# A change to a kernel

A Trainium2 kernel in raw Bass. Each change is traced through the code before it is run; then its result is given, and at the end why.

## The inputs

From the reference program:

~~~python
kernel_name = 'mk_flamingo_gated_d4_seqx_r8_d970b9'
~~~

The reference program's inputs, by name, type and shape:

~~~text
x: float32 [4, 256, 256]
ctx_512: float32 [4, 256, 64]
g_xattn: float32 [4]
g_ffn: float32 [4]
L0_xattn_Wq: float32 [64, 64]
L0_xattn_Wk: float32 [64, 64]
L0_xattn_gamma_raw: float32 []
L0_ffn_gate_w: float32 [16, 256]
L0_ffn_w13: float32 [16, 352, 256]
L0_ffn_w2: float32 [16, 256, 176]
L0_ffn_sw13: float32 [704, 256]
L0_ffn_sw2: float32 [256, 352]
L1_xattn_Wq: float32 [2048, 256]
L1_xattn_w_kc_q: float32 [16, 128, 192]
L1_xattn_w_kc_kv: float32 [16, 128, 64]
L1_xattn_W_qr: float32 [16, 192, 64]
L1_xattn_W_kr: float32 [16, 64, 64]
L1_xattn_Wo: float32 [256, 2048]
L1_ffn_w1: float32 [704, 256]
L1_ffn_w2: float32 [704, 256]
L1_ffn_w3: float32 [256, 704]
L2_xattn_Wc: float32 [256, 256]
L2_xattn_bc: float32 [256]
L2_ffn_W_base: float32 [256, 256]
L2_ffn_b_base: float32 [256]
L2_ffn_W_router: float32 [8, 256]
L2_ffn_A_w: float32 [8, 8, 256]
L2_ffn_B_w: float32 [8, 256, 8]
L3_xattn_Wq: float32 [256, 256]
L3_xattn_Wkv_expand: float32 [512, 64]
L3_xattn_Wout: float32 [256, 256]
L3_ffn_Wr: float32 [256, 8]
L3_ffn_br: float32 [8]
L3_ffn_Wd: float32 [8, 256, 16]
L3_ffn_bd: float32 [8, 16]
L3_ffn_Wu: float32 [8, 16, 256]
L3_ffn_bu: float32 [8, 256]
~~~

## The kernel

This version passes the check below. Parts that the changes do not touch are left out, as marked.

~~~python
from contextlib import ExitStack
import concourse.bass as bass
from concourse import mybir
F32 = mybir.dt.float32
BF16 = mybir.dt.bfloat16
ACT = mybir.ActivationFunctionType
ALU = mybir.AluOpType
AX = mybir.AxisListType.X
P = 128
NB = 4
S = 256
D = 256
TILES = NB * S // P
NH = 16
DC = 64
TOPK = int(S * 0.3)
E0, I0, K0 = 16, 176, 6
F0 = E0 * I0 + 2 * I0
CH0 = -(-F0 // P)
PAIRS0 = -(-CH0 // 2)
# ... lines 21 to 28 left out
ROUNDS = 2 * NB
PAIRS = NH // 2
ITEMS = ROUNDS * PAIRS
FOLD_AT = 3
ROUNDS_AT = {1: (0, 1), 2: (2, 3), 3: (4, 5), 4: (6,), 5: (7,), 6: (8,), 7: (9,)}
GRAPH_AT = 9
TURN_AT = 11
PHASES = ["moe", "latent", "ternary", "late"]
FILLS = {
    "moe": {0: 7, 1: 6, 2: 7, 3: 6, 4: 7, 5: 6, 6: 1},
# ... lines 39 to 44 left out
def normalised():
    order = []
    for b in range(NB):
        order += [("graph", b), ("moe", b)]
    order += [("latent", b) for b in range(NB)] + [("ternary", b) for b in range(NB)] + [("late", 0)]
    for n in range(ROUNDS + 1):
        if n + 1 < ROUNDS:
            order.append(("late", n + 1))
        if n:
            order.append(("job", n))
    return order
NORMALISED = normalised()
def after_moe(b):
    return NORMALISED.index(("moe", b + 1) if b + 1 < NB else ("latent", 0))
PAIRS1 = NH // 2
ITEMS1 = NB * PAIRS1
# ... lines 61 to 67 stand in the diff
        if n < ITEMS1:
            order.append((4, "t", n // PAIRS1, n % PAIRS1))
        if 1 <= n <= ITEMS1:
            order.append((6, "o", (n - 1) // PAIRS1, (n - 1) % PAIRS1))
        if n + 2 < ITEMS1:
            order.append((2 * (n % 2), "s", (n + 2) // PAIRS1, (n + 2) % PAIRS1))
        if n % PAIRS1 == TURN1_AT and n // PAIRS1 + 1 < NB:
            order.append((6, "turn", n // PAIRS1 + 1, 0))
        if n + Q_AHEAD < ITEMS1:
            order.append((6, "q", (n + Q_AHEAD) // PAIRS1, n % PAIRS1))
        if n >= 2 and (n - 2) % PAIRS1 == 0:
            order.append((7, "y", (n - 2) // PAIRS1, 0))
    return order
# ... lines 81 to 83 left out
def late_fills():
    order = [(0, "s", 0, 0), (2, "s", 0, 1)]
    for n in range(ITEMS + 1):
        r, p = n // PAIRS, n % PAIRS
        ahead = r + 1 < ROUNDS
        if n + 2 < ITEMS:
            order.append((2 * (n % 2), "s", (n + 2) // PAIRS, (n + 2) % PAIRS))
        if p == 0 and ahead:
            order.append((7, "turn", r + 1, 0))
        if p == 1 and r:
            order.append((7, "den", r - 1, 0))
        if p == 2 and ahead and causal(r + 1):
            order.append((7, "q", r + 1, 0))
        if p == 3 and ahead and causal(r + 1):
            order.append((7, "k", r + 1, 0))
        if p == 5 and r:
            order.append((7, "job_turn", r, 0))
        if p == 6 and r:
            order.append((7, "job_down", r, 0))
        if n < ITEMS:
            order += [(4, "t", r, p), (5, "tb", r, p)]
        if n and (n - 1) % 4 == 3:
            order.append((6, "o", (n - 1) // PAIRS, (n - 1) % PAIRS // 4))
        if p == 1 and r > 1:
            order.append((7, "job_mixed", r - 1, 0))
        if p == 2 and r:
            order.append((7, "y", r - 1, 0))
        if p == 3 and r > 1:
            order.append((7, "job_y", r - 1, 0))
        if p == 4 and ahead and causal(r + 1):
            order.append((7, "v", r + 1, 0))
        if p == 7:
            order.append((7, "den_turn", r, 0))
# ... lines 117 to 134 stand in the diff
            for bank, what, b, k in latent_fills() if phase == "latent" else late_fills():
                banks[bank].append((phase, what, b, k))
        else:
            for bank, n in FILLS[phase].items():
                banks[bank] += [(phase, b, k) for b in range(NB) for k in range(n)]
    return banks
BANK_FILLS = all_fills()
def fills_before(phase, bank):
    for n, key in enumerate(BANK_FILLS[bank]):
# ... lines 144 to 148 left out
def fill_at(phase, what, b, k=0):
    for bank, keys in BANK_FILLS.items():
        if (phase, what, b, k) in keys:
            return bank, keys.index((phase, what, b, k)) + 1
    raise KeyError((phase, what, b, k))
def build(nc, a, out):
    with ExitStack() as ctx:
# ... lines 156 to 159 left out
        PS = ctx.enter_context(nc.psum_tensor("PS", [P, 8, 512], F32))
# ... lines 161 to 169 left out
        ident = sb("ident", [P, P])
        identb = sb("identb", [P, P], BF16)
        ones = sb("ones", [P, P])
        gates = sb("gates", [P, 9])
        TG = sb("TG", [P, 9])
        CA = sb("CA", [P, 4])
        ctxT = sb("ctxT", [DC + 1, NB * S])
        W_g = sb("W_g", [P, 2, F0])
        W_u = sb("W_u", [P, 2, F0])
        W_d = sb("W_d", [P, CH0, D])
        W_r = sb("W_r", [P, 2, E0])
        sel_e = sb("sel_e", [P, F0], BF16)
# ... lines 182 to 196 left out
        NW = sb("NW", [P, 2, NH * DC])
        PM = sb("PM", [P, NH // 2, D])
        ropeN = sb("ropeN", [P, 2, 2, DC])
        VV = sb("VV", [P, TILES, 2 * DC])
# ... lines 201 to 217 left out
        FG = NH // 4
# ... lines 219 to 233 left out
        fold_b = sb("fold_b", [96, 4, 2, DC])
        fold_c = sb("fold_c", [P, 4, DC])
        wqk0 = sb("wqk0", [DC, 2, DC])
        qk0 = areas(W_d_flat, 0)(DC, 2, NB * S)
        mlp_w = sb("mlp_w", [P, 4 * H1 + CH1 * D])
        cut = areas(mlp_w, 0)
        sim = [cut(P, 2, S) for _ in range(NB)]
# ... lines 241 to 272 left out
        QM = [cut(P, 2, 2, S) for _ in range(2)]
# ... lines 274 to 285 left out
        ctxN = sb("ctxN", [P, TILES, DC])
        ctxNs = sb("ctxNs", [P, TILES, DC])
        r1, r2 = sb("r1", [P, 2 * DC]), sb("r2", [P, 2 * DC])
        filled = [sem(f"bank_filled{k}") for k in range(8)]
        drained = [sem(f"bank_drained{k}") for k in range(8)]
        consts_set = sem("consts_set")
        ident_ready = sem("ident_ready")
        context_loaded = sem("context_loaded")
        first_loaded = sem("first_loaded")
        fold_loaded = [sem(f"fold_loaded{n}") for n in range(2)]
        down_loaded = sem("down_loaded")
        router_loaded = sem("router_loaded")
        sel_loaded = sem("sel_loaded")
# ... lines 299 to 305 left out
        gates_ready = sem("gates_ready")
        qk_filled, qk_copied = sem("qk_filled"), sem("qk_copied")
        sim_filled, sim_scaled, sg_ready = sem("sim_filled"), sem("sim_scaled"), sem("sg_ready")
# ... lines 309 to 325 left out
        def next_no(phase, b):
            return NORMALISED.index((phase, 0)) + b + 1
        N_FIRST = 3
        @block.sync
        def _(sp):
            xv = a["x"].rearrange("(t p) d -> p t d", p=P)
            sp.dma_start(wqk0[:, :, :], a["wqk0"]).then_inc(context_loaded, 16)
            sp.dma_start(ctxT[0:DC, :], a["ctxT"]).then_inc(context_loaded, 16)
            sp.dma_start(ident[:, :], a["ident"]).then_inc(first_loaded, 16)
            sp.dma_start(gates[:, :], a["gates"]).then_inc(first_loaded, 16)
            sp.dma_start(X[:, :, :], xv).then_inc(first_loaded, 16)
            def fold_group(n):
# ... lines 338 to 364 stand in the diff
            sp.dma_start(w3[:, 0:full, :], a["w3T"][0:full * P, :].rearrange("(c p) d -> p c d", p=P)) \
                .then_inc(mlp_loaded, 16)
            sp.dma_start(w3[0:H1 - full * P, full, :], a["w3T"][full * P:H1, :]).then_inc(mlp_loaded, 16)
            sp.wait_ge(filled[6], fill("moe", 6, NB - 1, 0))
            for dst, name in ((half_rows, "half_rows"), (KG, "keys_2"), (VG, "values_2"), (wo_2, "wo_2"),
# ... lines 370 to 373 left out
                sp.dma_start(dst, a[name]).then_inc(late_loaded, 16)
            ov = out.rearrange("(t p) d -> p t d", p=P)
            for b in range(NB):
                bank, value = fill_at("late", "job_y", NB + 1 + b)
                sp.wait_ge(drained[bank], value)
                sp.dma_start(ov[:, 2 * b:2 * b + 2, :], X[:, 2 * b:2 * b + 2, :]).then_inc(stored, 16)
            sp.wait_ge(stored, 16 * NB)
        LATE = 16 * 19
        @block.gpsimd
        def _(pool):
# ... lines 384 to 396 left out
            for b in range(NB):
# ... lines 398 to 402 left out
                for e in range(2):
                    pool.tensor_tensor(VV[:, own, e * DC:(e + 1) * DC], halves[0], halves[1], ALU.add) \
# ... lines 405 to 408 left out
            def prepare(phase):
                def body(b, p, nb):
                    rstd(next_no(phase, b))
                return body
            for b in range(NB):
                rstd(next_no("latent", b))
            pool.wait_ge(filled[6], fill("moe", 6, NB - 1, 0))
# ... lines 416 to 418 left out
            for k, (w, c) in enumerate(((w12[:, 0:2, :], 0), (w12[:, 2:4, :], 1), (w3[:, 0:5, :], 2),
# ... lines 420 to 428 left out
                pool.tensor_tensor(wf, wf, less[0:parts, 0:n], ALU.subtract).then_inc(ternary_ready, 1)
                pool.wait_ge(ternary_ready, 3 * k + 3)
            pairs(pool, prepare("ternary"))
            for n in range(NORMALISED.index(("late", 1)), len(NORMALISED)):
# ... lines 433 to 451 stand in the diff
                    act.wait_ge(masked, b)
                act.activation(sg, sim[b], ACT.Tanh, scale=0.5).then_inc(sg_ready, 1)
            def evacuate(phase, what, b, k, *copies):
                bank, value = fill_at(phase, what, b, k)
                act.wait_ge(filled[bank], value)
                for dst, src in copies:
# ... lines 458 to 476 stand in the diff
                for i in range(2):
                    last = act.activation(EX[:, i, :], PS[:, 7, i * E0:(i + 1) * E0], ACT.Exp,
                                          bias=NMAX[:, i:i + 1], accum_out=Z[:, i:i + 1])
                last.then_inc(drained[7], 1)
                for c in range(PAIRS0):
                    g = c % 2
                    act.wait_ge(filled[g], fill("moe", g, b, c // 2))
                    if c >= 2:
                        act.wait_ge(drained[g], fill("moe", g, b, c // 2 - 1))
                    else:
                        act.wait_ge(drained[g], fill("moe", g, b, -1))
                    if c == PAIRS0 - 1:
                        act.activation(tanh_g[0:F0 % P, g, 0:S], PS[0:F0 % P, g, 0:S], ACT.Tanh, scale=0.5) \
                            .then_inc(tanh_ready, 1)
                    else:
                        act.activation(tanh_g[:, g, :], PS[:, g, :], ACT.Tanh, scale=0.5) \
                            .then_inc(tanh_ready, 1)
                    if c == 1:
                        evacuate("moe", "combine", b, 0, (CT[p][:, :], PS[:, 7, 0:P].bitcast(BF16)))
# ... lines 496 to 503 stand in the diff
                bank, _ = fill_at("latent", "kr", j)
                evacuate("latent", "kr", j, 0, (KR[:, 2 * j * S:(2 * j + 2) * S], PS[:, bank, :]))
            def query_out(m):
                b, i = m // PAIRS1, m % PAIRS1
                bank, _ = fill_at("latent", "q", b, i)
                evacuate("latent", "q", b, i, (qT1[:, m % (2 * PAIRS1), :], PS[:, bank, 0:S]))
            def latent_turned(b):
                bank, value = fill_at("latent", "turn", b)
                xt_out(value, (b + 1) % 2, bank)
            def exponents(n):
                act.wait_ge(row_max, n + 1)
                if n >= 2:
                    bank, value = fill_at("latent", "t", (n - 2) // PAIRS1, (n - 2) % PAIRS1)
# ... lines 517 to 525 left out
            def turned_out(n):
                if n >= 2:
                    bank, value = fill_at("latent", "o", (n - 2) // PAIRS1, (n - 2) % PAIRS1)
                    act.wait_ge(filled[bank], value)
                evacuate("latent", "t", n // PAIRS1, n % PAIRS1,
                         (PT[:, n % 2, :].rearrange("p (e s) -> p e s", e=2), PS[:, 4:6, :]))
            def outputs_out(n):
                evacuate("latent", "o", n // PAIRS1, n % PAIRS1, (OT1[:, n % 2, :], PS[:, 6, 0:S]))
# ... lines 534 to 555 left out
            def ternary(b, p, nb):
                for k in range(CH1):
# ... lines 558 to 563 left out
                    act.activation(tanh_g[0:m, k % 2, 0:S], PS[0:m, k % 3, 0:S], ACT.Tanh, scale=0.5) \
# ... lines 565 to 567 left out
            def masked_out(r, source):
                for e in range(2):
                    last = act.activation(QM[r % 2][:, e, :, :], source, ACT.Copy, scale=half_rows[:, e:e + 1])
                return last
            def late_queries(r):
                what = "q" if causal(r) else "turn"
# ... lines 574 to 658 left out
        def _(dve):
# ... lines 660 to 665 left out
            def start(at_):
                done[0], done[1] = at_, 0
# ... lines 668 to 681 left out
            def stats(b):
                link(dve.bn_stats(BN[:, 0, :], X[:, b * 2, :]))
                link(dve.bn_stats(BN[:, 1, :], X[:, b * 2 + 1, :]))
                part()
                dve.bn_aggr(MV[:, 0, :], BN[:, 0, :])
                dve.bn_aggr(MV[:, 1, :], BN[:, 1, :]).then_inc(mv_ready, 1)
            def normalise(n, b, used, bank=7):
                dve.wait_ge(rstd_ready, n + 1)
                if used is not None:
                    dve.wait_ge(filled[bank], used)
                for i in range(2):
                    last = dve.tensor_scalar(XN[:, i, :], X[:, b * 2 + i, :], MV[:, i, 0:1], RS[:, i:i + 1],
                                             ALU.subtract, ALU.mult)
                last.then_inc(xn_ready, 1)
# ... lines 696 to 701 left out
            for dst, value in ((neg_half[:, :], -0.5), (eps[:, :], 1e-5), (ones[:, :], 1.0),
                               (ctxT[DC:DC + 1, :], 1.0), (SC[:, :, :], LOW), (LG[:, :, :], LOW), (CM[:, :, :], 0.5),
                               (HW[:, :, :], 0.0), (WT[:, :], 0.0), (C3[:, :, :], 0.0)):
                last = dve.memset(dst, value)
            last.then_inc(consts_set, 1)
            rounds = (TOPK - 1) // 8
            def graph_round(b, r):
                if r == 0:
                    dve.wait_ge(sim_scaled, b + 1)
                cur = sim[b] if r == 0 else work
                for i in range(2):
                    last = dve.max(g8[:, i, :], cur[:, i, :])
                link(last)
                if r < rounds:
                    for i in range(2):
                        last = dve.match_replace(work[:, i, :], g8[:, i, :], cur[:, i, :], LOW)
                    link(last)
            def graph_mask(b):
# ... lines 720 to 722 left out
                for i in range(2):
                    last = dve.scalar_tensor_tensor(AM[:, i, :], sim[b][:, i, :], g8[:, i, kth:kth + 1],
                                                    sg[:, i, :], ALU.is_ge, ALU.mult)
                last.then_inc(masked, 1)
                dve.wait_ge(masked, b + 1)
            def graph_norm(b):
                n = NORMALISED.index(("graph", b))
                normalise(n, b, fill_at("moe", "turn", b - 2)[1] if b else None)
                dve.wait_ge(xn_ready, n + 1)
# ... lines 732 to 738 stand in the diff
                dve.wait_ge(drained[bank], value)
                xb = X[:, 2 * b:2 * b + 2, :]
# ... lines 741 to 748 stand in the diff
            link(dve.tensor_scalar(CA[:, 3:4], TG[:, 8:9], 0.125, 0.125, ALU.mult, ALU.add))
            link(dve.tensor_tensor(CA[:, 1:2], CA[:, 3:4], TG[:, 0:1], ALU.mult))
# ... lines 751 to 759 stand in the diff
            dve.wait_ge(consts_set, 1)
            def weight_sums():
                dve.wait_ge(mlp_loaded, 16 * 3)
                link(dve.memset(absum[:, :], 0.0))
                for k, w in enumerate((w12[:, 0:2, :], w12[:, 2:4, :], w3[:, 0:5, :])):
# ... lines 765 to 768 left out
            def thresholds():
                bank, value = fill_at("moe", "abs", 0)
                dve.wait_ge(filled[bank], value)
                dve.tensor_copy(mean_w[:, :], PS[:, bank, 0:4]).then_inc(drained[bank], 1)
                dve.wait_ge(drained[bank], value)
                link(dve.tensor_tensor(mean_w[:, 2:3], mean_w[:, 2:3], mean_w[:, 3:4], ALU.add))
# ... lines 775 to 780 stand in the diff
                dve.tensor_reduce(NMAX[:, :], PS[:, 7, 0:2 * E0].rearrange("p (a e) -> p a e", a=2), AX, ALU.max,
                                  negate=True).then_inc(nmax_ready, 1)
                dve.wait_ge(drained[bank], value)
                link(dve.reciprocal(RZ[:, :], Z[:, :]))
                for i in range(2):
# ... lines 786 to 807 left out
                for c in range(PAIRS0):
                    g, m, n = c % 2, P, 512
                    if c == PAIRS0 - 1:
                        m, n = F0 % P, S
                    dve.wait_ge(tanh_ready, b * PAIRS0 + c + 1)
                    dve.scalar_tensor_tensor(gated[0:m, 0:n], tanh_g[0:m, g, 0:n], 1.0, PS[0:m, g, 0:n],
                                             ALU.add, ALU.mult).then_inc(drained[g], 1)
                    dve.wait_ge(drained[g], fill("moe", g, b, c // 2))
                    dve.wait_ge(filled[2 + g], fill("moe", 2 + g, b, c // 2))
                    dve.tensor_tensor(hidden[0:m, 0:n], gated[0:m, 0:n], PS[0:m, 2 + g, 0:n], ALU.mult) \
                        .then_inc(drained[2 + g], 1)
                    dve.wait_ge(drained[2 + g], fill("moe", 2 + g, b, c // 2))
                    dve.wait_ge(filled[4 + g], fill("moe", 4 + g, b, c // 2))
                    if c >= 2:
                        dve.wait_ge(h_used, b * (PAIRS0 - 1) + c - 1)
                    dve.tensor_tensor(H[0:m, g, :, :].rearrange("p a s -> p (a s)")[:, 0:n], hidden[0:m, 0:n],
                                      PS[0:m, 4 + g, 0:n], ALU.mult).then_inc(drained[4 + g], 1)
                    if b + 1 < NB:
                        if c == 0:
                            stats(b + 1)
                        for r in ROUNDS_AT.get(c, ()):
                            graph_round(b + 1, r)
                        if c == 4:
                            graph_norm(b + 1)
# ... lines 832 to 837 left out
                            weight_sums()
                        if c == GRAPH_AT - 1:
                            thresholds()
                    if c == GRAPH_AT - 1:
                        stats((b + 1) % NB)
# ... lines 843 to 848 stand in the diff
                start(v_total[0])
            def sequence_end():
                v_total[0] = done[0] + done[1]
                start(v_total[0])
            def output(phase, b, gate):
# ... lines 854 to 860 left out
            def latent_maximum(n):
                bank = 2 * (n % 2)
                dve.wait_ge(filled[bank], fill_at("latent", "s", n // PAIRS1, n % PAIRS1)[1])
                dve.tensor_reduce(NM1[:, n % 2, :], PS[:, bank:bank + 2, :].rearrange("p e (i s) -> p (e i) s", i=2),
                                  AX, ALU.max, negate=True).then_inc(row_max, 1)
            def latent_scale(n):
                bank = 2 * (n % 2)
                dve.wait_ge(drained[bank], fill_at("latent", "s", n // PAIRS1, n % PAIRS1)[1])
                link(dve.reciprocal(DEN1[:, n % 2, :], DEN1[:, n % 2, :]))
# ... lines 870 to 883 stand in the diff
                b, p = n // PAIRS1, n % PAIRS1
                if n + 2 < ITEMS1:
                    latent_maximum(n + 2)
                    if p == TURN1_AT - 2 and b + 1 < NB:
                        stats((b + 2) % NB)
                    if p == TURN1_AT - 1 and b + 1 < NB:
                        latent_next(b + 1)
                    latent_scale(n + 2)
                if n >= PAIRS1 and p == 1:
                    output("latent", b - 1, TG[:, 1:2])
            sequence_end()
            def ternary(b, p, nb):
                dve.wait_ge(filled[6], fill("ternary", 6, b, -1))
                for k in range(CH1):
                    if k == 1:
                        stats(nb)
                    if k == 3:
                        normalise(next_no("ternary", b), nb, fill("ternary", 7, b, -1))
# ... lines 902 to 913 left out
            def late_norm(r):
                n = NORMALISED.index(("late", r))
                if r == 1:
                    used = fills_before("late", 7)
                else:
                    used = fill_at("late", "job_turn" if r > 2 else "turn", r - 2 if r > 2 else 1)[1]
                normalise(n, r % NB, used)
            def late_bias(r):
                dve.wait_ge(xn_ready, NORMALISED.index(("late", r)) + 1)
                add_bias(r, bc_2, TG[:, 2:3])
# ... lines 924 to 941 left out
            def inverses(r):
                bank, value = fill_at("late", "s", r, PAIRS - 1)
                dve.wait_ge(drained[bank], value)
                if r:
                    at_, turned = fill_at("late", "den_turn", r - 1)
                    dve.wait_ge(filled[at_], turned)
                dve.reciprocal(DENL[:, r % 2, :], DENL[:, r % 2, :]).then_inc(inverse_ready, 1)
            def divide(r):
                bank, value = fill_at("late", "den", r)
                dve.wait_ge(filled[bank], value)
                for c in range(2):
                    at_, turned = fill_at("late", "o", r, c)
                    dve.wait_ge(drained[at_], turned)
                dve.tensor_tensor(ON, OTR, PS[:, bank, :].rearrange("p (c s) -> p c s", c=2), ALU.mult) \
                    .then_inc(drained[bank], 1)
            def job_norm(r):
                n = NORMALISED.index(("job", r))
                what, at_ = ("turn", r + 1) if r + 1 < ROUNDS else ("job_turn", r - 1)
# ... lines 960 to 963 left out
            def job_down(r):
                kind, _ = job(r)
# ... lines 966 to 979 left out
            def job_choice(r):
                kind, _ = job(r)
# ... lines 982 to 1000 left out
            def job_weights(r):
                kind, _ = job(r)
# ... lines 1003 to 1020 left out
            def job_output(r):
# ... lines 1022 to 1025 left out
                dve.scalar_tensor_tensor(xb, PS[:, bank, :].rearrange("p (a d) -> p a d", a=2),
                                         TG[:, 6:7] if kind == "lora" else TG[:, 7:8], xb,
                                         ALU.mult, ALU.add).then_inc(drained[bank], 1)
                dve.wait_ge(drained[bank], value)
            def mixed(r):
                output("late", r, TG[:, 3:4] if causal(r) else TG[:, 2:3])
            sequence()
            late_maximum(0)
            stats(1)
            late_maximum(1)
            late_norm(1)
            add_bias(0, bc_2, TG[:, 2:3])
            late_bias(1)
            for n in range(ITEMS):
# ... lines 1040 to 1054 left out
                if p == 3 and r:
                    stats(job(r)[1])
                if p == 4 and r:
                    job_norm(r)
                if p == 5:
                    if r and job(r)[0] == "lora":
                        job_bias(r)
                    if r + 2 < ROUNDS:
                        stats((r + 2) % NB)
# ... lines 1064 to 1075 left out
            stats(NB - 1)
# ... lines 1077 to 1082 left out
        @block.tensor
        def _(pe):
            mm = pe.matmul
            pe.wait_ge(consts_set, 1)
            for k in range(8):
# ... lines 1088 to 1104 stand in the diff
                return bank
            def fold(n, k):
# ... lines 1107 to 1133 stand in the diff
                                            AM[:, i, m * P:(m + 1) * P], ident[:, :])
                last.then_inc(filled[bank], 1)
            def turn(n, drain):
                pe.wait_ge(xn_ready, n + 1)
                pe.wait_ge(drained[7], drain)
                for c in range(2):
                    for i in range(2):
                        last = pe.transpose(PS[:, 7, c * S + i * P:c * S + (i + 1) * P],
                                            XN[:, i, c * P:(c + 1) * P], ident[:, :])
# ... lines 1143 to 1153 stand in the diff
            for b in range(NB):
                p = b % 2
                begin("moe", "router", b)
                for i in range(2):
                    for c in range(2):
                        last = mm(PS[:, 7, i * E0:(i + 1) * E0], XT[p][:, c, i * P:(i + 1) * P], W_r[:, c, :],
                                  start=c == 0, stop=c == 1)
                last.then_inc(filled[7], 1)
                def chunks(c):
                    for f in range(2 * c, min(2 * c + 2, CH0)):
                        yield f, f % 2, f * P, min(P, F0 - f * P)
                def up(c):
                    for first, w in ((0, W_g), (2, W_u)):
                        k = first + c % 2
                        free("moe", k, b, c // 2)
                        for f, e, f0, m in chunks(c):
                            for d in range(2):
                                last = mm(PS[0:m, k, e * S:(e + 1) * S], w[:, d, f0:f0 + m], XT[p][:, d, :],
                                          start=d == 0, stop=d == 1)
                        last.then_inc(filled[k], 1)
                def weights(c):
                    k = 4 + c % 2
                    free("moe", k, b, c // 2)
                    if b == 0 and c == 0:
                        pe.wait_ge(sel_loaded, 16)
                    for f, e, f0, m in chunks(c):
                        last = mm(PS[0:m, k, e * S:(e + 1) * S], sel_e[:, f0:f0 + m], CT[p][:, :],
                                  start=True, stop=True)
                    last.then_inc(filled[k], 1)
                def down(c):
                    k = 4 + c % 2
                    pe.wait_ge(drained[k], fill("moe", k, b, c // 2))
                    if c == 0:
                        pe.wait_ge(down_loaded, 16 * 2)
                        free("moe", 6, b, 0)
                    for f, e, f0, m in chunks(c):
                        for i in range(2):
                            last = mm(PS[:, 6, i * D:(i + 1) * D], H[0:m, c % 2, e, i * P:(i + 1) * P],
                                      W_d[0:m, f, :], start=f == 0 and i == 0, stop=f == CH0 - 1,
                                      skip_group_check=True)
                    last.then_inc(h_used if c < PAIRS0 - 1 else filled[6], 1)
                for c in range(PAIRS0):
# ... lines 1196 to 1198 left out
                    if c == 1:
                        pe.wait_ge(comb_ready, b + 1)
                        begin("moe", "combine", b)
                        turned_w = PS[:, 7, 0:P].bitcast(BF16)
                        for i in range(2):
                            last = pe.transpose(turned_w[:, i * P:(i + 1) * P], C3[:, i, :], identb[:, :])
                        last.then_inc(filled[7], 1)
                        bank, value = fill_at("moe", "combine", b)
                        pe.wait_ge(drained[bank], value)
                    if c >= 1:
# ... lines 1209 to 1216 stand in the diff
                        pe.wait_ge(abs_ready, 1)
                        bank = begin("moe", "abs", 0)
                        mm(PS[:, bank, 0:4], ones[:, :], absum[:, :], start=True, stop=True) \
                            .then_inc(filled[bank], 1)
                    if c == TURN_AT:
                        turn(after_moe(b), fill_at("moe", "turn", b)[1] - 1)
                weights(PAIRS0 - 1)
                down(PAIRS0 - 2)
                down(PAIRS0 - 1)
            def latent_keys(j):
                if j == 0:
                    pe.wait_ge(kv_ready, 3 * NB)
                bank = begin("latent", "kr", j)
                for t in range(4):
                    last = pe.transpose(PS[:, bank, t * P:(t + 1) * P], VV[:, 4 * j + t, :], ident[:, :])
                last.then_inc(filled[bank], 1)
            def latent_turn(b):
                pe.wait_ge(xn_ready, next_no("latent", b) + 1)
                bank = begin("latent", "turn", b)
                for c in range(2):
                    for i in range(2):
                        last = pe.transpose(PS[:, bank, c * S + i * P:c * S + (i + 1) * P],
                                            XN[:, i, c * P:(c + 1) * P], ident[:, :])
                last.then_inc(filled[bank], 1)
            def latent_query(m):
                b, i = m // PAIRS1, m % PAIRS1
                if i == 0:
                    at_, turned = fill_at("latent", "turn", b - 1) if b else fill_at("moe", "turn", NB - 1)
                    pe.wait_ge(drained[at_], turned)
                bank = begin("latent", "q", b, i)
                for c in range(2):
                    last = mm(PS[:, bank, 0:S], NW[:, c, i * P:(i + 1) * P], XT[b % 2][:, c, :],
                              start=c == 0, stop=c == 1)
                last.then_inc(filled[bank], 1)
            def latent_scores(n):
                b, i = n // PAIRS1, n % PAIRS1
                if i == 0 and b % 2 == 0:
                    at_, keys = fill_at("latent", "kr", b // 2)
                    pe.wait_ge(drained[at_], keys)
                at_, query = fill_at("latent", "q", b, i)
                pe.wait_ge(drained[at_], query)
                bank = begin("latent", "s", b, i)
                for t in range(2):
                    for e in range(2):
                        rows = slice(e * DC, (e + 1) * DC)
                        last = mm(PS[:, bank + e, t * S:(t + 1) * S],
# ... lines 1263 to 1265 left out
            def latent_turned(n):
                pe.wait_ge(probs_scaled, n + 1)
                bank = begin("latent", "t", n // PAIRS1, n % PAIRS1)
                if n == 0:
                    at_, query = fill_at("latent", "q", 0, PAIRS1 - 1)
                    pe.wait_ge(drained[at_], query)
                for e in range(2):
                    for t in range(2):
                        for i in range(2):
                            col = (2 * e + i) * S + t * P
                            last = pe.transpose(PS[:, bank + e, t * S + i * P:t * S + (i + 1) * P],
                                                PR[:, n % 2, col:col + P], ident[:, :])
                last.then_inc(filled[bank], 1)
            def latent_values(n):
                b = n // PAIRS1
                at_, turned = fill_at("latent", "t", b, n % PAIRS1)
                pe.wait_ge(drained[at_], turned)
                bank = begin("latent", "o", b, n % PAIRS1)
                for t in range(2):
                    for e in range(2):
                        last = mm(PS[e * DC:(e + 1) * DC, bank, 0:S], VV[:, 2 * b + t, 0:DC],
# ... lines 1287 to 1289 left out
            def latent_output(n):
                b, i = n // PAIRS1, n % PAIRS1
                at_, values = fill_at("latent", "o", b, i)
                pe.wait_ge(drained[at_], values)
                bank, _ = fill_at("latent", "y", b)
# ... lines 1295 to 1301 left out
            for bank in (1, 3, 5):
                pe.wait_ge(drained[bank], fills_before("latent", bank))
# ... lines 1304 to 1357 left out
            def late_scores(n):
# ... lines 1359 to 1362 left out
                elif p == 0:
                    for what in ("q", "k") if causal(r) else ("turn",):
                        at_, value = fill_at("late", what, r)
                        pe.wait_ge(drained[at_], value)
# ... lines 1367 to 1381 left out
            def late_turned(n):
                r, p = n // PAIRS, n % PAIRS
                at_, value = fill_at("late", "s", r, p)
                pe.wait_ge(drained[at_], value)
# ... lines 1386 to 1397 left out
            def late_values(n):
                r, p = n // PAIRS, n % PAIRS
                c, e, tiles = heads_of(p)
                for half_ in ("t", "tb"):
                    at_, value = fill_at("late", half_, r, p)
                    pe.wait_ge(drained[at_], value)
                if p == 0 and causal(r):
                    at_, value = fill_at("late", "v", r)
                    pe.wait_ge(drained[at_], value)
                if p % 4 == 0:
                    begin("late", "o", r, c)
                for t in range(2):
                    q0 = P if causal(r) and t == 1 else 0
                    for x, j in enumerate(tiles):
# ... lines 1412 to 1414 left out
                        else:
                            at_ = h // 4 * 48 + 16 - 16 * e
# ... lines 1417 to 1424 left out
            def late_query(r):
                at_, value = fill_at("late", "turn", r)
                pe.wait_ge(drained[at_], value)
# ... lines 1428 to 1453 left out
            def denominators(r):
                at_, value = fill_at("late", "den_turn", r)
                pe.wait_ge(drained[at_], value)
# ... lines 1457 to 1460 left out
            def late_output(r):
                at_, value = fill_at("late", "den", r)
                pe.wait_ge(drained[at_], value)
# ... lines 1464 to 1472 left out
            def job_down(r):
                lora = job(r)[0] == "lora"
                at_, value = fill_at("late", "job_turn", r)
                pe.wait_ge(drained[at_], value)
# ... lines 1477 to 1484 left out
            def job_mixed(r):
                kind, _ = job(r)
# ... lines 1487 to 1493 left out
            def job_y(r):
                lora = job(r)[0] == "lora"
                at_, value = fill_at("late", "job_mixed", r)
                pe.wait_ge(drained[at_], value)
# ... lines 1498 to 1550 left out
def kernel(**inputs):
# ... lines 1552 to 1565 left out
    gates = np.concatenate([g["g_xattn"], g["g_ffn"], g["L0_xattn_gamma_raw"].reshape(1)])
# ... lines 1567 to 1581 left out
    arrays["wkq1T"] = groups(g["L1_xattn_w_kc_q"]).reshape(4, 4, P, 2, 96).transpose(0, 4, 3, 1, 2)
    arrays["wqr1T"] = groups(g["L1_xattn_W_qr"]).transpose(0, 3, 1, 2)
    arrays["wkr1T"] = groups(g["L1_xattn_W_kr"]).transpose(0, 3, 1, 2)
    arrays["wkv1"] = groups(g["L1_xattn_w_kc_kv"]).transpose(0, 2, 1, 3)
# ... lines 1586 to 1606 left out
    scale = np.zeros((P, 2), f32)
# ... lines 1608 to 1642 left out
~~~

## The check

Each version is built for the chip and then run in the instruction-level simulator with its race detector on. The run must end, and the outputs must be finite and agree with the reference within bounds. A version can fail by a data race, a semaphore race, a deadlock, NaN or inf, wrong values, a read of memory that it has not written, or a refusal by the build. The simulator fills memory that was never written with NaN and refuses most reads of bytes that still belong to an earlier tile.

## Change 1, to the kernel above

~~~diff
--- before.py
+++ after.py
@@ -61,7 +61,7 @@
 Q_AHEAD = PAIRS1
 TURN1_AT = 4
 def latent_fills():
-    order = [(6, "kr", 0, 0), (4, "q", 0, 0), (5, "q", 0, 1), (0, "s", 0, 0), (4, "q", 0, 2), (5, "q", 0, 3),
+    order = [(7, "kr", 0, 0), (4, "q", 0, 0), (5, "q", 0, 1), (0, "s", 0, 0), (4, "q", 0, 2), (5, "q", 0, 3),
              (2, "s", 0, 1), (7, "turn", 0, 0), (6, "kr", 1, 0)]
     order += [(4 + i % 2, "q", 0, i) for i in range(4, PAIRS1)]
     for n in range(ITEMS1 + 2):
@@ -117,18 +117,27 @@
     order += [(7, "den", ROUNDS - 1, 0), (7, "job_mixed", ROUNDS - 1, 0), (7, "job_y", ROUNDS - 1, 0), (7, "y", ROUNDS - 1, 0)]
     order += [(7, "job_" + step, ROUNDS, 0) for step in ("turn", "down", "mixed", "y")]
     return order
+START_FOLDS = [(0, 0), (0, 1), (0, 2), (0, 3), (1, 0), (1, 3), (1, 1), (1, 2), (2, 0), (2, 3)]
+LATER_FOLDS = [(2, 1), (2, 2), (3, 0), (3, 3), (3, 1), (3, 2)]
+def fold_phase(n, k):
+    return "begin" if (n, k) in START_FOLDS else "moe"
+def graph_phase(b):
+    return "moe" if b else "begin"
 def moe_fills():
-    order = [("fold", 0, k) for k in range(3)] + [("graph", 0, 0), ("fold", 0, 3), ("turn", -1, 0)]
+    order = [("turn", -1, 0)]
     for b in range(NB):
         order += [("router", b, 0), ("combine", b, 0)]
         if b + 1 < NB:
-            order += [("fold", b + 1, k) for k in range(4)] + [("graph", b + 1, 0)]
+            order += [("fold", n, k) for n, k in (LATER_FOLDS if b == 0 else ())] + [("graph", b + 1, 0)]
         else:
             order.append(("abs", 0, 0))
         order.append(("turn", b, 0))
     return [("moe",) + key for key in order]
 def all_fills():
     banks = {k: ["start"] for k in range(8)}
+    for m, (n, k) in enumerate(START_FOLDS):
+        banks[7 - m % 2].append(("begin", "fold", n, k))
+    banks[5].append(("begin", "graph", 0, 0))
     banks[7] += moe_fills()
     for phase in PHASES:
         if phase in ("latent", "late"):
@@ -338,27 +347,31 @@
                 for dst, name in zip(fold_w[n % 2], ("wq1", "wkq1T", "wqr1T", "wkr1T", "wkv1", "wo1T")):
                     sp.dma_start(dst, a[name][n]).then_inc(fold_loaded[n % 2], 16)
             fold_group(0)
+            fold_group(1)
             sp.dma_start(W_r[:, :, :], a["w_r0"]).then_inc(router_loaded, 16)
-            for k in range(3):
+            def expert_slice(k):
                 cols = slice(k * SLICE0, (k + 1) * SLICE0 if k < 2 else F0)
                 sp.dma_start(W_g[:, :, cols], a["w_g0"][:, :, cols]).then_inc(expert_loaded[k], 16)
                 sp.dma_start(W_u[:, :, cols], a["w_u0"][:, :, cols]).then_inc(expert_loaded[k], 16)
-                if k == 0:
-                    sp.dma_start(sel_e[:, :], a["sel_e"]).then_inc(sel_loaded, 16)
-                    sp.wait_ge(sim_filled, NB)
-                    full = F0 // P
-                    sp.dma_start(W_d[:, 0:full, :], a["w_d0"][0:full * P, :].rearrange("(c p) d -> p c d", p=P)) \
-                        .then_inc(down_loaded, 16)
-                    sp.dma_start(W_d[0:F0 - full * P, full, :], a["w_d0"][full * P:F0, :]) \
-                        .then_inc(down_loaded, 16)
-            fold_group(1)
+            expert_slice(0)
+            bank, value = fill_at("begin", "fold", 0, 3)
+            sp.wait_ge(filled[bank], value)
+            fold_group(2)
+            sp.dma_start(sel_e[:, :], a["sel_e"]).then_inc(sel_loaded, 16)
+            sp.wait_ge(sim_filled, NB)
+            full = F0 // P
+            sp.dma_start(W_d[:, 0:full, :], a["w_d0"][0:full * P, :].rearrange("(c p) d -> p c d", p=P)) \
+                .then_inc(down_loaded, 16)
+            sp.dma_start(W_d[0:F0 - full * P, full, :], a["w_d0"][full * P:F0, :]).then_inc(down_loaded, 16)
+            expert_slice(1)
+            bank, value = fill_at("begin", "fold", 1, 2)
+            sp.wait_ge(filled[bank], value)
+            fold_group(3)
+            expert_slice(2)
             sp.dma_start(ctxN[:, :, :], a["ctx"].rearrange("(t p) d -> p t d", p=P)).then_inc(rope_loaded, 16)
             sp.dma_start(ctxNs[:, :, :], a["ctx_swapped"].rearrange("(t p) d -> p t d", p=P)) \
                 .then_inc(rope_loaded, 16)
             sp.dma_start(ropeN[:, :, :, :], a["ropeN"]).then_inc(rope_loaded, 16)
-            for n in range(2, FG):
-                sp.wait_ge(filled[7], fill_at("moe", "fold", n - 2, 3)[1])
-                fold_group(n)
             sp.wait_ge(graph_added, NB)
             sp.dma_start(w12[:, :, :], a["w12"]).then_inc(mlp_loaded, 16)
             full = H1 // P
@@ -433,19 +446,15 @@
                 rstd(n)
         @block.scalar
         def _(act):
-            for n in range(2):
-                for k in range(2):
-                    act.wait_ge(qk_filled, 2 * n + k + 1)
-                    act.activation(qk0[:, k, n * 512:(n + 1) * 512], PS[0:DC, 4 + 2 * k + n, :], ACT.Copy) \
-                        .then_inc(qk_copied, 1)
-                for b in (2 * n, 2 * n + 1):
-                    act.wait_ge(sim_filled, b + 1)
-                    act.activation(sim[b], PS[:, b, :].rearrange("p (a b) -> p a b", a=2), ACT.Copy, scale=0.0625) \
-                        .then_inc(sim_scaled, 1)
-            act.wait_ge(first_loaded, 16 * N_FIRST)
-            act.activation(TG[:, 0:8], gates[:, 0:8], ACT.Tanh)
-            act.activation(TG[:, 8:9], gates[:, 8:9], ACT.Tanh, scale=0.5).then_inc(gates_ready, 1)
-            act.activation(identb[:, :], ident[:, :], ACT.Copy).then_inc(ident_ready, 1)
+            def projected_out(b):
+                act.wait_ge(qk_filled, b + 1)
+                act.activation(qk0[:, :, b * S:(b + 1) * S],
+                               PS[0:DC, 4 + b % 2, :].rearrange("p (k s) -> p k s", k=2), ACT.Copy) \
+                    .then_inc(qk_copied, 1)
+            def similarity_out(b):
+                act.wait_ge(sim_filled, b + 1)
+                act.activation(sim[b], PS[:, b, :].rearrange("p (a b) -> p a b", a=2), ACT.Copy, scale=0.0625) \
+                    .then_inc(sim_scaled, 1)
             def edge_gates(b):
                 act.wait_ge(sim_scaled, b + 1)
                 if b:
@@ -458,19 +467,33 @@
                     last = act.activation(dst, src, ACT.Copy)
                 last.then_inc(drained[bank], 1)
             def fold_out(n, k):
-                dst, src = [(fold_b[:, :, :, :], PS[0:96, 7, :].rearrange("p (h c d) -> p h c d", h=4, c=2)),
-                            (fold_c[:, :, :], PS[:, 7, 0:4 * DC].rearrange("p (h d) -> p h d", h=4)),
-                            (NW[:, :, 4 * n * DC:(4 * n + 4) * DC], PS[:, 7, :].rearrange("p (c n) -> p c n", c=2)),
-                            (PM[:, 2 * n:2 * n + 2, :], PS[:, 7, :].rearrange("p (h d) -> p h d", h=2))][k]
-                evacuate("moe", "fold", n, k, (dst, src))
+                bank, _ = fill_at(fold_phase(n, k), "fold", n, k)
+                dst, src = [(fold_b[:, :, :, :], PS[0:96, bank, :].rearrange("p (h c d) -> p h c d", h=4, c=2)),
+                            (fold_c[:, :, :], PS[:, bank, 0:4 * DC].rearrange("p (h d) -> p h d", h=4)),
+                            (NW[:, :, 4 * n * DC:(4 * n + 4) * DC],
+                             PS[:, bank, :].rearrange("p (c n) -> p c n", c=2)),
+                            (PM[:, 2 * n:2 * n + 2, :], PS[:, bank, :].rearrange("p (h d) -> p h d", h=2))][k]
+                evacuate(fold_phase(n, k), "fold", n, k, (dst, src))
+            projected_out(0)
+            similarity_out(0)
+            act.wait_ge(first_loaded, 16 * N_FIRST)
+            act.activation(TG[:, 0:8], gates[:, 0:8], ACT.Tanh)
+            act.activation(TG[:, 8:9], gates[:, 8:9], ACT.Tanh, scale=0.5).then_inc(gates_ready, 1)
+            for b in range(1, NB):
+                projected_out(b)
+                fold_out(0, b - 1)
+                similarity_out(b)
+            act.activation(identb[:, :], ident[:, :], ACT.Copy).then_inc(ident_ready, 1)
+            fold_out(0, 3)
             edge_gates(0)
-            for k in range(4):
-                fold_out(0, k)
+            for n, k in START_FOLDS[4:9]:
+                fold_out(n, k)
             def xt_out(value, p, bank=7):
                 act.wait_ge(filled[bank], value)
                 act.activation(XT[p][:, :, :], PS[:, bank, :].rearrange("p (c s) -> p c s", c=2), ACT.Copy) \
                     .then_inc(drained[bank], 1)
             xt_out(fill_at("moe", "turn", -1)[1], 0)
+            fold_out(*START_FOLDS[9])
             for b in range(NB):
                 p = b % 2
                 act.wait_ge(nmax_ready, b + 1)
@@ -496,8 +519,8 @@
                     if b + 1 < NB:
                         if c == 2:
                             edge_gates(b + 1)
-                        if FOLD_AT <= c < FOLD_AT + 4:
-                            fold_out(b + 1, c - FOLD_AT)
+                        if b == 0 and 0 <= c - FOLD_AT < len(LATER_FOLDS):
+                            fold_out(*LATER_FOLDS[c - FOLD_AT])
                     if c == TURN_AT:
                         xt_out(fill_at("moe", "turn", b)[1], 1 - p)
             def keys_out(j):
@@ -732,7 +755,7 @@
                 xb = X[:, 2 * b:2 * b + 2, :]
                 link(dve.scalar_tensor_tensor(xb, XN[:, :, :], CA[:, 0:1], xb, ALU.mult, ALU.add))
             def graph_add(b):
-                bank, value = fill_at("moe", "graph", b)
+                bank, value = fill_at(graph_phase(b), "graph", b)
                 dve.wait_ge(filled[bank], value)
                 dve.tensor_tensor(S2, AM, PS[:, bank, :].rearrange("p (a s) -> p a s", a=2), ALU.add) \
                     .then_inc(drained[bank], 1)
@@ -741,8 +764,7 @@
                 dve.scalar_tensor_tensor(xb, S2, CA[:, 1:2], xb, ALU.mult, ALU.add).then_inc(graph_added, 1)
                 dve.wait_ge(graph_added, b + 1)
             start(0)
-            for r in range(rounds):
-                graph_round(0, r)
+            graph_round(0, 0)
             dve.wait_ge(gates_ready, 1)
             link(dve.tensor_scalar(CA[:, 2:3], TG[:, 8:9], -0.5, 0.5, ALU.mult, ALU.add))
             link(dve.tensor_tensor(CA[:, 0:1], CA[:, 2:3], TG[:, 0:1], ALU.mult))
@@ -751,9 +773,12 @@
             link(dve.tensor_scalar(CA[:, 2:3], TG[:, 5:6], 0.5, None, ALU.mult))
             dve.wait_ge(first_loaded, 16 * N_FIRST)
             stats(0)
-            graph_round(0, rounds)
+            graph_round(0, 1)
+            graph_round(0, 2)
+            graph_norm(0)
+            for r in range(3, rounds + 1):
+                graph_round(0, r)
             graph_mask(0)
-            graph_norm(0)
             graph_add(0)
             stats(0)
             normalise(1, 0, None)
@@ -775,6 +800,9 @@
                 link(dve.tensor_scalar(mean_w[:, 0:3], mean_w[:, 0:3], 1.0 / (H1 * D), 1e-8, ALU.mult, ALU.add))
                 dve.tensor_scalar(thr[:, 0, :], mean_w[:, 0:3], 0.5, None, ALU.mult)
                 dve.tensor_scalar(thr[:, 1, :], mean_w[:, 0:3], -0.5, None, ALU.mult).then_inc(thr_ready, 1)
+            def latent_next(b):
+                bank, used = fill_at("latent", "turn", b - 1) if b else fill_at("moe", "turn", NB - 1)
+                normalise(next_no("latent", b), (b + 1) % NB, used, bank)
             for b in range(NB):
                 bank, value = fill_at("moe", "router", b)
                 dve.wait_ge(filled[bank], value)
@@ -843,6 +871,10 @@
                     if c == GRAPH_AT:
                         normalise(after_moe(b), (b + 1) % NB,
                                   fill_at("moe", "turn", b - 1)[1])
+                    if b == NB - 1 and c == TURN_AT:
+                        stats(1)
+                    if b == NB - 1 and c == PAIRS0 - 1:
+                        latent_next(0)
                 add_residual("moe", b, TG[:, 4:5])
             v_total[0] = done[0] + done[1]
             def sequence():
@@ -870,14 +902,9 @@
                 rows = PR[:, n % 2, :].rearrange("p (k s) -> p k s", k=4)
                 dve.tensor_tensor(rows, rows, DEN1[:, n % 2, :].unsqueeze(2).to_broadcast([P, 4, S]), ALU.mult) \
                     .then_inc(probs_scaled, 1)
-            def latent_next(b):
-                bank, used = fill_at("latent", "turn", b - 1) if b else fill_at("moe", "turn", NB - 1)
-                normalise(next_no("latent", b), (b + 1) % NB, used, bank)
             sequence()
             latent_maximum(0)
-            stats(1)
             latent_maximum(1)
-            latent_next(0)
             latent_scale(0)
             latent_scale(1)
             for n in range(ITEMS1 + 2):
@@ -1088,17 +1115,17 @@
                 pe.sem_inc(filled[k], 1)
                 pe.sem_inc(drained[k], 1)
             pe.wait_ge(context_loaded, 16 * 2)
-            for n in range(2):
+            def projected(b):
                 for k in range(2):
-                    mm(PS[0:DC, 4 + 2 * k + n, :], wqk0[:, k, :], ctxT[0:DC, n * 512:(n + 1) * 512],
-                       start=True, stop=True).then_inc(qk_filled, 1)
-                pe.wait_ge(qk_copied, 2 * n + 2)
-                for b in (2 * n, 2 * n + 1):
-                    for i in range(2):
-                        last = mm(PS[:, b, i * S:(i + 1) * S], qk0[:, 0, (2 * b + i) * P:(2 * b + i + 1) * P],
-                                  qk0[:, 1, b * S:(b + 1) * S], start=True, stop=True)
-                    last.then_inc(sim_filled, 1)
-            pe.wait_ge(first_loaded, 16 * N_FIRST)
+                    last = mm(PS[0:DC, 4 + b % 2, k * S:(k + 1) * S], wqk0[:, k, :], ctxT[0:DC, b * S:(b + 1) * S],
+                              start=True, stop=True)
+                last.then_inc(qk_filled, 1)
+            def similarity(b):
+                pe.wait_ge(qk_copied, b + 1)
+                for i in range(2):
+                    last = mm(PS[:, b, i * S:(i + 1) * S], qk0[:, 0, (2 * b + i) * P:(2 * b + i + 1) * P],
+                              qk0[:, 1, b * S:(b + 1) * S], start=True, stop=True)
+                last.then_inc(sim_filled, 1)
             def begin(phase, what, b, k=0):
                 bank, value = fill_at(phase, what, b, k)
                 pe.wait_ge(drained[bank], value - 1)
@@ -1107,27 +1134,30 @@
                 wq1, wkq1T, wqr1T, wkr1T, wkv1, wo1T = fold_w[n % 2]
                 if k == 0:
                     pe.wait_ge(fold_loaded[n % 2], 16 * 6 * (n // 2 + 1))
-                begin("moe", "fold", n, k)
+                if k in (1, 2):
+                    at_, value = fill_at(fold_phase(n, k - 1), "fold", n, k - 1)
+                    pe.wait_ge(drained[at_], value)
+                bank = begin(fold_phase(n, k), "fold", n, k)
                 for h in range(4):
                     if k == 3:
                         q = DC * (h % 2)
-                        last = mm(PS[q:q + DC, 7, (h // 2) * S:(h // 2 + 1) * S], wkv1[:, h, :],
+                        last = mm(PS[q:q + DC, bank, (h // 2) * S:(h // 2 + 1) * S], wkv1[:, h, :],
                                   wo1T[:, h, :], start=True, stop=True)
                         continue
                     for c in range(2):
                         if k == 0:
-                            last = mm(PS[0:96, 7, (h * 2 + c) * DC:(h * 2 + c + 1) * DC],
+                            last = mm(PS[0:96, bank, (h * 2 + c) * DC:(h * 2 + c + 1) * DC],
                                       wqr1T[:, h, c * 96:(c + 1) * 96], wkr1T[:, h, :], start=True, stop=True)
                         elif k == 1:
-                            last = mm(PS[:, 7, h * DC:(h + 1) * DC], wkq1T[:, c, h, :], fold_b[:, h, c, :],
+                            last = mm(PS[:, bank, h * DC:(h + 1) * DC], wkq1T[:, c, h, :], fold_b[:, h, c, :],
                                       start=c == 0, stop=c == 1)
                         else:
-                            last = mm(PS[:, 7, c * S + h * DC:c * S + (h + 1) * DC],
+                            last = mm(PS[:, bank, c * S + h * DC:c * S + (h + 1) * DC],
                                       wq1[:, h, c * P:(c + 1) * P], fold_c[:, h, :], start=True, stop=True)
-                last.then_inc(filled[7], 1)
+                last.then_inc(filled[bank], 1)
             def graph_turn(b):
                 pe.wait_ge(masked, b + 1)
-                bank = begin("moe", "graph", b)
+                bank = begin(graph_phase(b), "graph", b)
                 for m in range(2):
                     for i in range(2):
                         last = pe.transpose(PS[:, bank, m * S + i * P:m * S + (i + 1) * P],
@@ -1143,11 +1173,21 @@
                 last.then_inc(filled[7], 1)
             def free(phase, k, b, n):
                 pe.wait_ge(drained[k], fill(phase, k, b, n - 1))
-            for k in range(3):
-                fold(0, k)
+            projected(0)
+            similarity(0)
+            for b in range(1, NB):
+                projected(b)
+                fold(0, b - 1)
+                similarity(b)
+            fold(0, 3)
+            pe.wait_ge(first_loaded, 16 * N_FIRST)
+            for n, k in START_FOLDS[4:7]:
+                fold(n, k)
             graph_turn(0)
-            fold(0, 3)
+            for n, k in START_FOLDS[7:9]:
+                fold(n, k)
             turn(1, fill_at("moe", "turn", -1)[1] - 1)
+            fold(*START_FOLDS[9])
             pe.wait_ge(sim_scaled, NB)
             pe.wait_ge(router_loaded, 16)
             pe.wait_ge(ident_ready, 1)
@@ -1209,8 +1249,8 @@
                         weights(c - 1)
                     if c >= 2:
                         down(c - 2)
-                    if b + 1 < NB and FOLD_AT <= c < FOLD_AT + 4:
-                        fold(b + 1, c - FOLD_AT)
+                    if b == 0 and 0 <= c - FOLD_AT < len(LATER_FOLDS):
+                        fold(*LATER_FOLDS[c - FOLD_AT])
                     if c == GRAPH_AT and b + 1 < NB:
                         graph_turn(b + 1)
                     elif c == GRAPH_AT:
~~~

### Trace

1. The hunks in order.
 - `latent_fills`: kr 0 moves from bank 6 to bank 7.
 - Fill tables: ten start folds alternate between banks 7 and 6 under phase "begin", graph 0 goes to bank 5, and six later folds stay in the moe list of bank 7.
 - SP: fold groups, expert slices, W_d and rope loads are reordered (`fold_w`, `fold_loaded`, `expert_loaded`, `down_loaded`).
 - ACT: per-batch `projected_out` and `similarity_out` (qk0, sim, `qk_filled`, `qk_copied`). `fold_out` takes its bank from the table. Gates, identb, `edge_gates` and folds are reordered.
 - ACT moe: six later folds at b = 0, c = 3..8.
 - DVE: `graph_add` takes its bank by phase, `graph_norm(0)` comes before rounds 3..9, and `stats(1)`/`latent_next(0)` move into the last moe pass.
 - PE: per-batch `projected`/`similarity`, `fold` with bank and k-1 wait, new start order, later folds at b = 0.

2. Fill values. `banks[7 - m % 2]` gives bank 7: start 1, (0,0) 2, (0,2) 3, (1,0) 4, (1,1) 5, (2,0) 6, turn -1 at 7. Bank 6: start 1, (0,1) 2, (0,3) 3, (1,3) 4, (1,2) 5, (2,3) 6. Bank 5: start 1, graph 2. START and LATER together name all 16 (n, k) pairs once. The body of `fills_before` is partly left out. Its printed loop enumerates the same lists, so longer lists raise its counts.

3. Projection, banks 4 and 5. `projected(0)` writes bank 4, columns 0:256 and 256:512, and the second matmul increments `qk_filled`. ACT waits for 1, copies `[64, 2, 256]` into `qk0[:, :, 0:256]`, and `qk_copied` becomes 1. Can `projected(2)` overwrite bank 4 while ACT reads it? `similarity(0)` waited for `qk_copied` 1 on the PE first, so no. Trip 3 in bank 5 follows `similarity(1)`'s wait for 2. `similarity(b)` reads query columns `(2 * b + i) * P`, which is b*256 + 128i, inside the copied slice. Two `start=True` groups in one bank are each a single matmul, so cleared bits cost nothing.

4. Banks 0..3 hold the similarities, each read by ACT after its own `sim_filled`. The PE still executes `pe.wait_ge(sim_scaled, NB)` before moe reuses those banks.

5. Graph 0 in bank 5: its `begin` waits only for `drained[5]` >= 1, which the start supplies. Is projection 3 still being read there? `similarity(3)` waits for `qk_copied` 4 earlier in the PE stream. Moe's first use of bank 5 waits, through `free`, for the earlier fills, including DVE's drain in `graph_add`.

6. Start folds. PE: projected 1, fold (0,0), similarity 1, projected 2, fold (0,1), similarity 2, projected 3, fold (0,2), similarity 3, fold (0,3). ACT mirrors this with copies. Fold (0,1) in another bank could read `fold_b` before it is written; the new wait `pe.wait_ge(drained[at_], value)` asks for `drained[7]` >= 2. Fold (0,2) waits for `drained[6]` >= 2, which covers `fold_c`. Fold (1,1) waits for (1,0), value 4, and (1,2) waits for (1,1), value 5. (2,1) in moe looks up (2,0) under "begin", value 6.

7. WAR on the single `fold_b`: `fold_out(1,0)` follows filled (1,0), issued after matmul (0,1). The Trainium skill's TensorE page says matmuls start and complete in program order, so (0,1) has finished reading. (2,0) follows (1,1) and (3,0) follows (2,1). For `fold_c`, (1,1) follows (0,2), (2,1) follows (1,2) and (3,1) follows (2,2). All hold.

8. Weights in `fold_w`. Group 2 overwrites slot 0 after `filled[6]` >= 3, the fill of (0,3), the last fold of group 0. Group 3 overwrites slot 1 after `filled[6]` >= 5, the fill of (1,2), the last of group 1's order (1,0), (1,3), (1,1), (1,2). `fold_loaded` reaches 96, then 192, and each second batch is issued after the first was consumed. The allocation of `fold_w` is left out. Group 1 now loads before `sim_filled`; nothing printed puts it over qk0, and it already had to coexist with the W_d load.

9. Could SP stall the start? It waits for fill (0,3), then `sim_filled` 4, then fill (1,2). Of the fold groups, PE's path to these needs only groups 0 and 1, loaded before the waits. Fold (2,0) needs group 2, issued after the first wait. W_d overwrites qk0 only after `sim_filled` 4, when all reads are over. Expert slice 2 comes after (1,2), which precedes all moe work on PE.

10. Cycle among ACT, DVE and PE. ACT sets the gates after `similarity_out(0)`; DVE's `gates_ready` wait follows `graph_round(0, 0)`, needing only that similarity. `edge_gates(0)` precedes ACT's folds 4..8, so DVE's mask can be made. PE does (1,0), (1,3), (1,1), then `graph_turn(0)`, then (1,2), (2,0). ACT's wait for (1,2) waits for the PE, which waits for `masked`, and DVE needs no later ACT work. `turn(1, 6)` needs `drained[7]` 6, the copy of (2,0), which ACT makes before `xt_out`. (2,3) follows on both engines. No cycle.

11. DVE start order: rounds = 75 // 8 = 9; calls 0, 1, 2, then 3..9, complete. `graph_norm(0)` uses `CA[:, 0:1]`, linked earlier, and `stats(0)`, issued earlier. It gives `xn_ready` 1. The second `stats(0)` remains after `graph_add`, whose `graph_added` wait closes X. Norm and addition both still precede it.

12. Later folds. CH0 = 25 and PAIRS0 = 13, so c = 3..8 exists. Bank 7 order: router, combine, six folds, graph 1, turn 0; PE issues combine at c = 1, folds at 3..8, graph at 9, turn at 11. Fold (3,2) at c = 8 needs ACT's copy of (3,1) after tanh 7. Graph 1 needs the copy after tanh 8. Those tanhs need DVE drains of chunks 5 and 6, whose inputs the PE issued by then. Closed.

13. NW and PM readers: bank 6 copies are covered by `free("moe", 6, 0, 0)`, which waits for `drained[6]` >= 6. Bank 7 copies are covered by later moe `begin` waits. ACT's last bank 6 increment therefore precedes DVE's residual increment, so no wait mixes them.

14. Moved normalise. At b = 3, c = 9 the latent 0 norm is written and PE turns it at c = 11. DVE's `stats(1)` at c = 11 follows that norm's reads; X for batch 1 took its moe residual two passes earlier. At c = 12 `latent_next(0)` waits for filled turn 3 before overwriting XN. Pool's `rstd(next_no("latent", b))` supplies RS, and the stats order is unchanged. The PE's turn 3 needs nothing from DVE after c = 11. `latent_next` is now defined before use and keeps its later calls.

15. kr 0 in bank 7: `begin` waits for turn 3's drain by ACT. Is the lost bank 6 wait needed for KR? ACT writes KR only after the kr 0 transposes, which the PE completes after every moe matmul. The last down products required H written, so DVE's chunk work is over too. On DVE only `latent_next(0)` and the residual may remain, the residual reading bank 6 and X. kr 1 now waits for that drain itself, and the latent 0 turn waits for the kr 0 drain. Banks come from `fill_at` on both engines. The latent call sequence is partly left out.

16. Weighing: no fault is met on the printed lines. The riskiest new access is the read of `fold_b`/`fold_c` across two banks, closed by the wait for the drain of k-1. Next is bank 5's reuse for graph 0, closed by `pe.wait_ge(qk_copied, b + 1)` at b = 3. What remains is the unseen `fold_w` placement and latent call order. The forecast is a pass.

Verdict before the run: it passes the check (chance of passing: 88 in 100).

### Result

The version passed the check. It also gave the right result on a Trainium2 chip.

## Why change 1 passed

A near version failed with a data race:

~~~text
RaceCondition: Single-core race (core 0)
WRITE(fold_b) without proper synchronization with prior op READ(fold_b) which is PE instruction #19, but this WRITE is only synchronized with PE instructions through #14.
Prior Instruction I-4087 :  PE Matmult wait:S[bank_drained6]>=1 out=[dt.float32@PS_set+3072:[[4096, 128], [1, 64]]] in=[dt.float32@fold_b_set:[[512, 96], [1, 64]], dt.float32@arena_set+1024:[[8992, 96], [1, 128]]] start_tensor_calc=True stop_tensor_calc=False tile_size=(128, 128) tile_position=(0, 0) 
[cut]
~~~

From that version to this one:

~~~diff
--- before.py
+++ after.py
@@ -1135,4 +1135,7 @@
                 if k == 0:
                     pe.wait_ge(fold_loaded[n % 2], 16 * 6 * (n // 2 + 1))
+                if k in (1, 2):
+                    at_, value = fill_at(fold_phase(n, k - 1), "fold", n, k - 1)
+                    pe.wait_ge(drained[at_], value)
                 bank = begin(fold_phase(n, k), "fold", n, k)
                 for h in range(4):
~~~

The easiest place to break was the move of the start folds onto two banks. `fold_b` and `fold_c` exist once each. Fold k = 1 reads `fold_b`, which ACT copies from fold k = 0, and k = 2 reads the `fold_c` copied from k = 1. While every fold used bank 7, `begin` waited for `drained[7]`, and that increment came from the copy, so one wait covered the bank and the data. With `banks[7 - m % 2]` the previous fold's bank differs: fold (0, 1) opens bank 6, where `begin` asks only for `drained[6]` >= 1, set at the start.

The near version lacked the three lines `if k in (1, 2):` to `pe.wait_ge(drained[at_], value)`. Its message shows a Matmult with `wait:S[bank_drained6]>=1`, writing `PS_set+3072` (bank 6) and reading `fold_b`: the first matmul of fold (0, 1). Counting PE matmuls from 1 puts it at #19 and the last of fold (0, 0) at #14, where the WRITE's synchronization stops. The writer is not named; it is likely the copy in `fold_out(0, 0)`. The passing version waits for `drained[7]` >= 2 before that read. The rule, that a read in another bank needs a wait that covers its writer's copy, follows from the code and the message.

The trace in hindsight. The forecast was right. Step 6 decided it: it asked whether fold (0, 1) could read `fold_b` early and closed that with `drained[7]` >= 2, the wait that the near version lacked. Step 7 closed the reverse overwrites, which rest on the in-order completion of matmuls that the TensorE page states. The fill values, the group waits of 3 and 5 and the rounds and chunk counts recount correctly. Steps 2, 8 and 15 rested partly on left-out lines: the body of `fills_before`, the placement of `fold_w` and the latent call order. The pass settles these doubts for the check, and the correct chip result agrees.

To carry over. When work that used one PSUM bank is spread over two, check whether the old bank-drained wait also guarded an SBUF copy read by the next step. If so, the reader needs a wait that covers the copy, such as one on the drain of the bank that the copy came from.
